# A small GpSimd instruction on its own scratch tile ahead of each accumulating scatter in the expert phase, and the input conversion in the host wrapper

A Trainium2 kernel in raw Bass, reviewed for correctness before it was run.

## The reference

~~~python
import numpy as np
import jax
import jax.numpy as jnp
def _softmax(x, axis=-1):
    return jax.nn.softmax(x, axis=axis)
def _gelu(x):
    return jax.nn.gelu(x, approximate=True)
def _silu(x):
    return jax.nn.silu(x)
def _sigmoid(x):
    return jax.nn.sigmoid(x)
def _layernorm(x, axis=-1, eps=1e-05):
    m = jnp.mean(x, axis=axis, keepdims=True)
    v = jnp.var(x, axis=axis, keepdims=True)
    return (x - m) / jnp.sqrt(v + eps)
def _scatter_add(tgt, idx, src, axis=0):
    return tgt.at[idx].add(src)
def _segment_sum(src, seg, n):
    return jax.ops.segment_sum(src, seg, n)
kernel_name = 'mk_xattn_ffn_d1_seqx_r4_6858bc'
def setup_inputs(seed: int=0):
    np.random.seed(seed)
    _w = jnp.asarray
    def _rec_inputs():
        import jax
        import jax.numpy as jnp
        _rk = jax.random.key(seed)
        x = -0.0002928 + 1 * jax.random.normal(jax.random.fold_in(_rk, 1), (8, 256, 256), jnp.float32)
        _lenS = 256 - jax.random.randint(jax.random.fold_in(_rk, 7), (8,), 0, max(1, 256 // 4) + 1, jnp.int32)
        _lenS2 = 120 - jax.random.randint(jax.random.fold_in(_rk, 8), (8,), 0, max(1, 120 // 4) + 1, jnp.int32)
        _ctx_1024P = jax.random.normal(jax.random.fold_in(_rk, 11), (8, 16, 256), jnp.float32)
        _ctx_1024c = jax.random.dirichlet(jax.random.fold_in(_rk, 511), 0.3 * jnp.ones((16,), jnp.float32), (8, 120))
        _ctx_1024t = jnp.einsum('bsk,bkd->bsd', _ctx_1024c, _ctx_1024P)
        _ctx_1024t = _ctx_1024t * jax.lax.rsqrt(jnp.mean(jnp.square(_ctx_1024t)) + 1e-12) * 0.953939
        ctx_1024 = -1.39393e-06 + 0.999914 * (_ctx_1024t + 0.3 * jax.random.normal(jax.random.fold_in(_rk, 611), (8, 120, 256), jnp.float32))
        _validS = jnp.arange(256)[None, :] < _lenS[:, None]
        _validS2 = jnp.arange(120)[None, :] < _lenS2[:, None]
        _causal = jnp.tril(jnp.ones((256, 256), dtype=bool))
        mask_BxSxS2_bk1 = jnp.broadcast_to(_validS2[:, None, :], (8, 256, 120))
        return (x, ctx_1024, mask_BxSxS2_bk1)
    x, ctx_1024, mask_BxSxS2_bk1 = _rec_inputs()
    def _L0_xattn_setup():
        import jax, jax.numpy as jnp
        import numpy as np
        B, T, C = (2, 512, 256)
        H, DQK, DV = (16, 64, 64)
        def _split_heads(x, d):
            b, t, _ = x.shape
            return x.reshape(b, t, H, d).transpose(0, 2, 1, 3)
        key = jax.random.key(seed)
        ks = jax.random.split(key, 8)
        s = 0.03
        Q = jax.random.normal(ks[0], (B, T, C), jnp.float32)
        K = jax.random.normal(ks[1], (B, T, C), jnp.float32)
        V = jax.random.normal(ks[2], (B, T, C), jnp.float32)
        mask = jnp.broadcast_to(jnp.triu(jnp.ones((T, T), bool), 1), (B, T, T))
        Wq = jax.random.normal(ks[3], (C, H * DQK), jnp.float32) * s
        Wk = jax.random.normal(ks[4], (C, H * DQK), jnp.float32) * s
        Wv = jax.random.normal(ks[5], (C, H * DV), jnp.float32) * s
        Wo = jax.random.normal(ks[6], (H * DV, C), jnp.float32) * s
        bq = jnp.zeros((H * DQK,), jnp.float32)
        bk = jnp.zeros((H * DQK,), jnp.float32)
        bv = jnp.zeros((H * DV,), jnp.float32)
        bo = jnp.zeros((C,), jnp.float32)
        return {'Q': Q, 'K': K, 'V': V, 'mask': mask, 'Wq': Wq, 'bq': bq, 'Wk': Wk, 'bk': bk, 'Wv': Wv, 'bv': bv, 'Wo': Wo, 'bo': bo}
    _L0_xattn_all = _L0_xattn_setup()
    _L0_xattn_in = {k: v for k, v in _L0_xattn_all.items() if k in ('Wq', 'bq', 'Wk', 'bk', 'Wv', 'bv', 'Wo', 'bo')}
    del _L0_xattn_all
    def _L0_ffn_setup():
        import jax, jax.numpy as jnp
        import numpy as np
        B, S, H = (2, 512, 256)
        F = 1024
        E = 8
        TOP_K = 2
        SHARED_SCALE = 0.1
        EPS = 1e-09
        def _moe_forward(x3, Wg, W1, b1, W2, b2, Ws1, bs1, Ws2, bs2):
            b, s, h = x3.shape
            x = x3.reshape(-1, h)
            T = x.shape[0]
            logits = x @ Wg
            probs = jax.nn.softmax(logits, axis=-1)
            vals, idx = jax.lax.top_k(probs, TOP_K)
            weights = vals / (jnp.sum(vals, axis=-1, keepdims=True) + EPS)
            cw = jnp.zeros((T, E), dtype=x.dtype).at[jnp.arange(T)[:, None], idx].set(weights)
            hpre = jnp.einsum('th,ehf->tef', x, W1) + b1
            act = jax.nn.silu(hpre)
            y = jnp.einsum('tef,efh->teh', act, W2) + b2
            out = jnp.einsum('te,teh->th', cw, y)
            shared = jax.nn.silu(x @ Ws1 + bs1) @ Ws2 + bs2
            out = out + SHARED_SCALE * shared
            return out.reshape(b, s, h)
        key = jax.random.key(seed)
        ks = jax.random.split(key, 10)
        sc = 0.02
        return {'hidden_states': jax.random.normal(ks[0], (B, S, H), dtype=jnp.float32), 'Wg': jax.random.normal(ks[1], (H, E), dtype=jnp.float32) * sc, 'W1': jax.random.normal(ks[2], (E, H, F), dtype=jnp.float32) * sc, 'b1': jnp.zeros((E, F), dtype=jnp.float32), 'W2': jax.random.normal(ks[3], (E, F, H), dtype=jnp.float32) * sc, 'b2': jnp.zeros((E, H), dtype=jnp.float32), 'Ws1': jax.random.normal(ks[4], (H, F), dtype=jnp.float32) * sc, 'bs1': jnp.zeros((F,), dtype=jnp.float32), 'Ws2': jax.random.normal(ks[5], (F, H), dtype=jnp.float32) * sc, 'bs2': jnp.zeros((H,), dtype=jnp.float32)}
    _L0_ffn_all = _L0_ffn_setup()
    _L0_ffn_in = {k: v for k, v in _L0_ffn_all.items() if k in ('Wg', 'W1', 'b1', 'W2', 'b2', 'Ws1', 'bs1', 'Ws2', 'bs2')}
    del _L0_ffn_all
    return {'x': x, 'ctx_1024': ctx_1024, 'mask_BxSxS2_bk1': mask_BxSxS2_bk1, 'L0_xattn_Wq': _L0_xattn_in['Wq'], 'L0_xattn_bq': _L0_xattn_in['bq'], 'L0_xattn_Wk': _L0_xattn_in['Wk'], 'L0_xattn_bk': _L0_xattn_in['bk'], 'L0_xattn_Wv': _L0_xattn_in['Wv'], 'L0_xattn_bv': _L0_xattn_in['bv'], 'L0_xattn_Wo': _L0_xattn_in['Wo'], 'L0_xattn_bo': _L0_xattn_in['bo'], 'L0_ffn_Wg': _L0_ffn_in['Wg'], 'L0_ffn_W1': _L0_ffn_in['W1'], 'L0_ffn_b1': _L0_ffn_in['b1'], 'L0_ffn_W2': _L0_ffn_in['W2'], 'L0_ffn_b2': _L0_ffn_in['b2'], 'L0_ffn_Ws1': _L0_ffn_in['Ws1'], 'L0_ffn_bs1': _L0_ffn_in['bs1'], 'L0_ffn_Ws2': _L0_ffn_in['Ws2'], 'L0_ffn_bs2': _L0_ffn_in['bs2']}
def reference(x, ctx_1024, mask_BxSxS2_bk1, L0_xattn_Wq, L0_xattn_bq, L0_xattn_Wk, L0_xattn_bk, L0_xattn_Wv, L0_xattn_bv, L0_xattn_Wo, L0_xattn_bo, L0_ffn_Wg, L0_ffn_W1, L0_ffn_b1, L0_ffn_W2, L0_ffn_b2, L0_ffn_Ws1, L0_ffn_bs1, L0_ffn_Ws2, L0_ffn_bs2):
    import jax
    import jax.numpy as jnp
    def _L0_xattn_ref(Q, K, V, mask, Wq, bq, Wk, bk, Wv, bv, Wo, bo):
        import jax, jax.numpy as jnp
        import numpy as np
        B, T, C = (2, 512, 256)
        H, DQK, DV = (16, 64, 64)
        def _split_heads(x, d):
            b, t, _ = x.shape
            return x.reshape(b, t, H, d).transpose(0, 2, 1, 3)
        q = _split_heads(Q @ Wq + bq, DQK)
        k = _split_heads(K @ Wk + bk, DQK)
        v = _split_heads(V @ Wv + bv, DV)
        scores = jnp.einsum('bhqd,bhkd->bhqk', q, k) / jnp.sqrt(jnp.float32(DQK))
        scores = jnp.where(mask[:, None, :, :], -jnp.inf, scores)
        weights = jax.nn.softmax(scores, axis=-1)
        attn = jnp.einsum('bhqk,bhkd->bhqd', weights, v)
        out = attn.transpose(0, 2, 1, 3).reshape(Q.shape[0], Q.shape[1], H * DV)
        return out @ Wo + bo
    def _L0_ffn_ref(hidden_states, Wg, W1, b1, W2, b2, Ws1, bs1, Ws2, bs2):
        import jax, jax.numpy as jnp
        import numpy as np
        B, S, H = (2, 512, 256)
        F = 1024
        E = 8
        TOP_K = 2
        SHARED_SCALE = 0.1
        EPS = 1e-09
        def _moe_forward(x3, Wg, W1, b1, W2, b2, Ws1, bs1, Ws2, bs2):
            b, s, h = x3.shape
            x = x3.reshape(-1, h)
            T = x.shape[0]
            logits = x @ Wg
            probs = jax.nn.softmax(logits, axis=-1)
            vals, idx = jax.lax.top_k(probs, TOP_K)
            weights = vals / (jnp.sum(vals, axis=-1, keepdims=True) + EPS)
            cw = jnp.zeros((T, E), dtype=x.dtype).at[jnp.arange(T)[:, None], idx].set(weights)
            hpre = jnp.einsum('th,ehf->tef', x, W1) + b1
            act = jax.nn.silu(hpre)
            y = jnp.einsum('tef,efh->teh', act, W2) + b2
            out = jnp.einsum('te,teh->th', cw, y)
            shared = jax.nn.silu(x @ Ws1 + bs1) @ Ws2 + bs2
            out = out + SHARED_SCALE * shared
            return out.reshape(b, s, h)
        return _moe_forward(hidden_states, Wg, W1, b1, W2, b2, Ws1, bs1, Ws2, bs2)
    x = x + _L0_xattn_ref(_layernorm(x, axis=-1), ctx_1024, ctx_1024, mask_BxSxS2_bk1, L0_xattn_Wq, L0_xattn_bq, L0_xattn_Wk, L0_xattn_bk, L0_xattn_Wv, L0_xattn_bv, L0_xattn_Wo, L0_xattn_bo)
    x = x + _L0_ffn_ref(_layernorm(x, axis=-1), L0_ffn_Wg, L0_ffn_W1, L0_ffn_b1, L0_ffn_W2, L0_ffn_b2, L0_ffn_Ws1, L0_ffn_bs1, L0_ffn_Ws2, L0_ffn_bs2)
    return x
_drawn_inputs = setup_inputs
def setup_inputs(seed=0):
    import zlib
    import numpy as np
    out = dict(_drawn_inputs(seed))
    spreads = {'L0_xattn_bq': (0.0, 0.61),
     'L0_xattn_bk': (0.0, 0.8),
     'L0_xattn_bv': (0.0, 0.1),
     'L0_xattn_bo': (0.0, 0.1),
     'L0_ffn_b1': (0.0, 0.334),
     'L0_ffn_b2': (0.0, 0.1),
     'L0_ffn_bs1': (0.0, 0.8),
     'L0_ffn_bs2': (0.0, 0.8)}
    factors = {'L0_ffn_Ws1': 5.721, 'L0_ffn_Ws2': 5.41}
    for name, (base, spread) in spreads.items():
        noise = np.random.default_rng([zlib.crc32(name.encode()), seed]).standard_normal(out[name].shape)
        drawn = base * np.exp(spread * noise) if base else spread * noise
        out[name] = jnp.asarray(drawn.astype(out[name].dtype))
    for name, factor in factors.items():
        out[name] = (out[name] * factor).astype(out[name].dtype)
    return out
~~~

## The kernel before

This version passed the check below.

Parts that the change does not touch are left out, as marked.

~~~python
import concourse.bass as bass
from concourse import mybir
from contextlib import ExitStack
F32 = mybir.dt.float32
F32R = mybir.dt.float32r
BF16 = mybir.dt.bfloat16
I32 = mybir.dt.int32
U32 = mybir.dt.uint32
U8 = mybir.dt.uint8
ALU = mybir.AluOpType
ACT = mybir.ActivationFunctionType
AX = mybir.AxisListType
def xattn_moe_kernel(nc, x, ctx_in, mask, wq, bq, wk, bk, wv, bv, wo, bo,
                     wg, w1, b1, w2, b2, ws1, bs1, ws2, bs2, out):
    B, S, C = x.shape
    SK = ctx_in.shape[1]
    HD = wq.shape[1]
    D = 64
    P = 128
    KC = C // P
    PAIRS = HD // P
    TILES = B * S // P
    GB = 2
    G = B // GB
    GT = TILES // G
    QT = S // P
    GW = GT * P
    SK2 = 2 * SK
    VW = 3 * D
    EPS = 1e-5
    SHARED = 0.1
    NE = wg.shape[1]
    F = w1.shape[2]
    NBLK = 2 * TILES + NE - 1
    NOBODY = B * S
    ROW = C + 9
    MASKED = -1e30
    es = ExitStack()
    with es:
        def sem(name):
            return es.enter_context(nc.semaphore(name))
        def sb(name, shape, dt, stack=es):
            return stack.enter_context(nc.sbuf_tensor(name, shape, dt))
# ... lines 44 to 52 left out
        slots = nc.dram_tensor("slots", (NBLK * P, ROW), F32, kind="Internal").ap()
# ... lines 54 to 92 left out
        def pb(name):
            return ps.enter_context(nc.psum_tensor(name, [P, 512], F32))
# ... lines 95 to 98 left out
        names = """pad padded ve x2_kept bias_in mask_in ctx_in w_hi w_lo const zeros ln1 xbo xcopied xt ct
                   xt_hi xt_lo ct_hi ct_lo vp v_hi_s v_lo_s mb qk_q qk_k q_hi_s k_hi_s q_lo_s k_lo_s
                   sc mx sub ex sm rc nrm tp p_hi p_lo pv a_hi a_lo wo_d x2 ln2 dv_st dv_ag dv_rs""".split()
        s = {n: sem(n) for n in names}
        x_in = [sem(f"x_in{g}") for g in range(G)]
        wraw_in = [sem(f"wraw_in{i}") for i in range(4)]
        x_v = x.rearrange("b (t p) c -> p (b t) c", p=P)
        m_v = mask.rearrange("b (t p) k -> p (b t) k", p=P)
        w_views = [wv.rearrange("(k p) n -> p k n", p=P), wk.rearrange("(k p) n -> p k n", p=P),
                   wq.rearrange("(k p) n -> p k n", p=P), wo.rearrange("(k p) n -> p k n", p=P)]
        ctx_v = ctx_in.rearrange("b k c -> k b c")
        def w_of(i, lo, view=None):
            return (wt_lo if lo else wt_hi)[:, i, :].rearrange("p (k n) -> p k n", n=(w_views[i] if view is None else view).shape[2])
        def three(pe, o, st, mo, first, last):
            nc.tensor.matmul(o, st(0), mo(0), start=first, stop=False)
            nc.tensor.matmul(o, st(0), mo(1), start=False, stop=False)
            return nc.tensor.matmul(o, st(1), mo(0), start=False, stop=last)
        with nc.Block() as block:
            @block.sync
            def _(sp):
# ... lines 119 to 141 left out
                sp.wait_ge(s["padded"], 16)
            @block.gpsimd
            def _(pool):
                def rsqrt(stat):
                    pool.wait_ge(s["dv_ag"], stat * GT + GT)
                    nc.gpsimd.tensor_tensor(vareps[:, :], mv[:, :, 1], epst[:, :], ALU.add).then_inc(s["ve"], 1)
                    pool.wait_ge(s["ve"], stat + 1)
                    nc.gpsimd.tensor_tensor(rstd[:, :], vareps[:, :], mhalf[:, :], ALU.pow).then_inc(s["dv_rs"], 1)
                nc.gpsimd.memset(mhalf[:, :], -0.5).then_inc(s["zeros"], 1)
                nc.gpsimd.memset(epst[:, :], EPS).then_inc(s["zeros"], 1)
                nc.gpsimd.memset(ident[:, :], 0.0).then_inc(s["zeros"], 1)
                nc.gpsimd.memset(identb[:, :], 0.0).then_inc(s["zeros"], 1)
                pool.wait_ge(s["zeros"], 4)
                for m in (ident, identb):
                    nc.gpsimd.affine_select(out=m[:, :], in_=m[:, :], compare_op=ALU.not_equal, fill=1.0, base=0,
                                            pattern=[[-1, P]], channel_multiplier=1).then_inc(s["const"], 1)
                for z in (k_hi, k_lo, v_hi, v_lo):
                    nc.gpsimd.memset(z[:].bitcast(F32), 0.0).then_inc(s["const"], 1)
                for g in range(G):
                    rsqrt(g)
                for i in range(4):
                    pool.wait_ge(s["w_hi"], i + 1)
                    nc.gpsimd.tensor_tensor(wt_lo[:, i, :], stage[:, i % 2, :], wt_hi[:, i, :].bitcast(F32),
                                            ALU.subtract).then_inc(s["w_lo"], 1)
                    if i == 0:
                        pool.wait_ge(s["bias_in"], 64)
                pool.wait_ge(s["w_lo"], 4)
                nc.gpsimd.memset(padrow[:, :], 0.0).then_inc(s["pad"], 1)
                pool.wait_ge(s["pad"], 1)
                nc.gpsimd.memset(padrow[:, C:C + 1].bitcast(I32), NOBODY).then_inc(s["pad"], 1)
                for t in range(G):
                    pool.wait_ge(s["ln1"], t + 1)
                    nc.gpsimd.tensor_tensor(xall[:, t * GT:(t + 1) * GT, :], xall[:, t * GT:(t + 1) * GT, :],
                                            bo_bc[:, :].rearrange("p (a c) -> p a c", a=1).broadcast_to([P, GT, C]),
                                            ALU.add).then_inc(s["xbo"], 1)
                with pool.Fori(0, G) as g:
                    pool.wait_ge(s["xt"], g * KC)
                    nc.gpsimd.tensor_copy(xhat[:, :, :], xrows[:, bass.ds(g * GT, GT), 0:C]).then_inc(s["xcopied"], 1)
                    for p in range(PAIRS):
                        for b in range(GB):
                            pool.wait_ge(s["rc"], (g * PAIRS + p) * GB + b + 1)
                            pt = pr[:, p % 2, b * QT:(b + 1) * QT, :, :]
                            nc.gpsimd.tensor_tensor(
                                pt, pt, rsum[:, p % 2, b * QT:(b + 1) * QT, :].rearrange("p t (h a) -> p t h a", a=1)
                                .broadcast_to([P, QT, 2, SK]), ALU.mult).then_inc(s["nrm"], 1)
                    pool.wait_ge(s["x2"], g * 2 + 2)
                    nc.gpsimd.tensor_copy(xall[:, bass.ds(g * GT, GT), :], x2g).then_inc(s["x2_kept"], 1)
                    rsqrt(g + G)
            @block.scalar
# ... lines 191 to 249 left out
            def _(dve):
# ... lines 251 to 267 left out
                with dve.Fori(0, G) as g:
# ... lines 269 to 289 left out
                    def qk_lo(p):
                        dve.wait_ge(s["q_hi_s"], g * PAIRS + p + 1)
                        nc.vector.scalar_tensor_tensor(out=q_lo[:, :], in0=bank_q[:, :], scalar=bqk[:, 0, p:p + 1],
                                                       in1=q_hi[:, :].bitcast(F32), op0=ALU.add, op1=ALU.subtract).then_inc(s["q_lo_s"], 1)
                        dve.wait_ge(s["k_hi_s"], 2 * (g * PAIRS + p + 1))
                        for e in range(2):
                            r = slice(e * D, (e + 1) * D)
                            nc.vector.scalar_tensor_tensor(
                                out=k_lo[r, :, e * SK:(e + 1) * SK],
                                in0=bank_k[r, 0:GB * SK].rearrange("p (b k) -> p b k", b=GB), scalar=bqk[r, 1, p:p + 1],
                                in1=k_hi[r, :, e * SK:(e + 1) * SK].bitcast(F32), op0=ALU.add, op1=ALU.subtract).then_inc(s["k_lo_s"], 1)
                    def max_sub(p):
                        n = g * PAIRS + p
# ... lines 303 to 314 left out
                    def sums(p):
                        n = g * PAIRS + p
                        for b in range(GB):
                            dve.wait_ge(s["ex"], n * GB + b + 1)
                            nc.vector.tensor_reduce(ssum[:, p % 2, b * QT:(b + 1) * QT, :],
                                                    pr[:, p % 2, b * QT:(b + 1) * QT, :, :], AX.X, ALU.add).then_inc(s["sm"], 1)
                            dve.wait_ge(s["sm"], n * GB + b + 1)
                            nc.vector.reciprocal(rsum[:, p % 2, b * QT:(b + 1) * QT, :],
# ... lines 323 to 329 left out
                    def a_lo(p):
                        dve.wait_ge(s["a_hi"], g * PAIRS + p + 1)
                        nc.vector.scalar_tensor_tensor(out=aT_lo[:, p, :], in0=bank_o[:, :], scalar=bqk[:, 2, p:p + 1],
                                                       in1=aT_hi[:, p, :].bitcast(F32), op0=ALU.add, op1=ALU.subtract).then_inc(s["a_lo"], 1)
                    qk_lo(0)
                    for p in range(PAIRS):
# ... lines 336 to 345 left out
                    for h in range(2):
# ... lines 347 to 352 left out
                        nc.vector.tensor_tensor(x2g[:, 2 * h:2 * h + 2, :],
                                                (bank_m, bank_k)[h][:, :].rearrange("p (t c) -> p t c", t=2), xa,
                                                ALU.add).then_inc(s["x2"], 1)
                    dve.wait_ge(s["x2"], g * 2 + 2)
                    norm(lambda t: x2g[:, t, :], "ln2", g + G,
# ... lines 358 to 465 left out
        NF = F // P
        TE = TILES * NE
# ... lines 468 to 500 left out
        r.close()
        s.update({n: sem(n) for n in """zt_in ztp z_hi z_lo wgin wsh_hi wsh_lo lgt rexp rdve rpre rios
                  wsin bsin xb2 hp silu h_hi h_lo yp ysum outst scat iot rowsready placed routed""".split()})
        ws_in = [sem(f"ws_in{i}") for i in range(2)]
        ws_views = [ws1.rearrange("(k p) n -> p k n", p=P), ws2.rearrange("(k p) n -> p k n", p=P)]
        at_assign = []
        zbanks = [bank_q, bank_k, bank_m, bank_o]
        with nc.Block() as block:
            @block.sync
            def _(sp):
# ... lines 511 to 516 left out
                sp.wait_ge(s["outst"], 16 * G)
            @block.gpsimd
            def _(pool):
                nc.gpsimd.iota(iotas[:, 0:NE], pattern=[[-1, NE]], base=NE, channel_multiplier=0).then_inc(s["iot"], 1)
                nc.gpsimd.iota(iotas[:, NE:NE + TILES], pattern=[[P, TILES]], base=0, channel_multiplier=1).then_inc(s["iot"], 1)
                nc.gpsimd.iota(iotas[:, NE + TILES:], pattern=[[1, NBLK]], base=0, channel_multiplier=0).then_inc(s["iot"], 1)
                nc.gpsimd.memset(onesb[:, :], 1.0).then_inc(s["iot"], 1)
                nc.gpsimd.memset(ones8[:, :], 1.0).then_inc(s["iot"], 1)
                nc.gpsimd.memset(reset[:, :, :], 1.0).then_inc(s["iot"], 1)
                pool.wait_ge(s["iot"], 6)
                nc.gpsimd.affine_select(out=below[:, :], in_=onesb[:, :], compare_op=ALU.is_gt, fill=0.0, base=0,
                                        pattern=[[1, P]], channel_multiplier=-1).then_inc(s["iot"], 1)
                nc.gpsimd.memset(reset[:, :, 0:1], 0.0).then_inc(s["iot"], 1)
                for i in range(2):
                    pool.wait_ge(s["wsh_hi"], i + 1)
                    nc.gpsimd.tensor_tensor(wt_lo[:, i, :], stage[:, i, :], wt_hi[:, i, :].bitcast(F32),
                                            ALU.subtract).then_inc(s["wsh_lo"], 1)
                pool.wait_ge(s["placed"], 1)
                for t in range(TILES):
                    for c in range(2):
                        nc.gpsimd.indirect_dma_start(
                            out=slots, out_offset=bass.IndirectOffsetOnAxis(ap=place[:, c, t:t + 1].bitcast(U32), axis=0),
                            in_=xrows[:, t, :], in_offset=None).then_inc(s["scat"], 16)
                pool.wait_ge(s["scat"], 2 * TILES * 16)
            @block.scalar
            def _(act):
# ... lines 543 to 567 left out
            def _(dve):
                steps = [0]
                def link(ins):
                    steps[0] += 1
                    ins.then_inc(s["rdve"], 1)
                    dve.wait_ge(s["rdve"], steps[0])
                def over(v, n):
                    return v.rearrange("p (t a) -> p t a", a=1).broadcast_to([P, v.shape[1], n])
                dve.wait_ge(s["wgin"], 17)
                nc.vector.tensor_tensor(wg_lo[:, :, :], wg_raw[:, :, :], wg_hi[:, :, :].bitcast(F32), ALU.subtract).then_inc(s["wgin"], 1)
                for j in range(G * KC):
                    dve.wait_ge(s["z_hi"], j + 1)
                    c = slice((j // KC) * GW, (j // KC + 1) * GW)
                    nc.vector.tensor_tensor(zT_lo[:, j % KC, c], zbanks[j % 4][:, :], zT_hi[:, j % KC, c].bitcast(F32), ALU.subtract).then_inc(s["z_lo"], 1)
                lg = bank_t[0][:, 0:TE].rearrange("p (t e) -> p t e", e=NE)
                dve.wait_ge(s["lgt"], 1)
                link(nc.vector.tensor_reduce(rm["m"][:, :], lg, AX.X, ALU.max))
                link(nc.vector.tensor_tensor(rt["d"][:, :, :], lg, over(rm["m"][:, :], NE), ALU.subtract))
                dve.wait_ge(s["rexp"], 1)
                link(nc.vector.tensor_reduce(rm["sum"][:, :], rt["p"][:, :, :], AX.X, ALU.add))
                link(nc.vector.reciprocal(rm["rs"][:, :], rm["sum"][:, :]))
                link(nc.vector.tensor_tensor(rt["p"][:, :, :], rt["p"][:, :, :], over(rm["rs"][:, :], NE), ALU.mult))
                dve.wait_ge(s["iot"], 8)
                link(nc.vector.tensor_copy(falling[:, :], iotas[:, 0:NE]))
                link(nc.vector.tensor_copy(xrows[:, :, C].bitcast(I32), iotas[:, NE:NE + TILES]))
                link(nc.vector.tensor_copy(blockno[:, :], iotas[:, NE + TILES:]))
                fall = falling[:, :].rearrange("p (a e) -> p a e", a=1).broadcast_to([P, TILES, NE])
                def pick(prob, m, t, oh):
                    link(nc.vector.tensor_reduce(m, prob, AX.X, ALU.max))
                    link(nc.vector.tensor_tensor(rt["eq"][:, :, :], prob, over(m, NE), ALU.is_equal))
                    link(nc.vector.tensor_tensor(rt["eq"][:, :, :], rt["eq"][:, :, :], fall, ALU.mult))
                    link(nc.vector.tensor_reduce(t, rt["eq"][:, :, :], AX.X, ALU.max))
                    link(nc.vector.tensor_tensor(oh, fall, over(t, NE), ALU.is_equal))
                pick(rt["p"][:, :, :], rm["m1"][:, :], rm["t1"][:, :], rt["oh1"][:, :, :])
                link(nc.vector.scalar_tensor_tensor(out=rt["p2"][:, :, :], in0=rt["oh1"][:, :, :], scalar=-2.0,
                                                    in1=rt["p"][:, :, :], op0=ALU.mult, op1=ALU.add))
                pick(rt["p2"][:, :, :], rm["m2"][:, :], rm["t2"][:, :], rt["oh2"][:, :, :])
                link(nc.vector.tensor_tensor(assign[:, :, :].rearrange("p e t -> p t e"), rt["oh1"][:, :, :], rt["oh2"][:, :, :], ALU.add))
                at_assign.append(steps[0])
                link(nc.vector.scalar_tensor_tensor(out=rm["den"][:, :], in0=rm["m1"][:, :], scalar=1e-9,
                                                    in1=rm["m2"][:, :], op0=ALU.add, op1=ALU.add))
                link(nc.vector.reciprocal(rm["rden"][:, :], rm["den"][:, :]))
                link(nc.vector.tensor_tensor(rm["w1"][:, :], rm["m1"][:, :], rm["rden"][:, :], ALU.mult))
                link(nc.vector.tensor_tensor(rm["w2"][:, :], rm["m2"][:, :], rm["rden"][:, :], ALU.mult))
                link(nc.vector.tensor_tensor(rt["eq"][:, :, :], rt["oh1"][:, :, :], over(rm["w1"][:, :], NE), ALU.mult))
                link(nc.vector.tensor_tensor(rt["tmp"][:, :, :], rt["oh2"][:, :, :], over(rm["w2"][:, :], NE), ALU.mult))
                link(nc.vector.tensor_tensor(xrows[:, :, C + 1:C + 1 + NE], rt["eq"][:, :, :], rt["tmp"][:, :, :], ALU.add))
                dve.wait_ge(s["rpre"], 1)
                pre = bank_t[1][:, 0:TE].rearrange("p (e t) -> p e t", t=TILES)
                tot = bank_t[1][:, TE:2 * TE].rearrange("p (e t) -> p e t", t=TILES)
                flat1 = lambda v: v.rearrange("p e t -> p (e t)")
                link(nc.vector.tensor_tensor_scan(flat1(inc[:, :, :]), flat1(reset[:, :, :]), bank_t[1][:, TE:2 * TE], 0.0, ALU.mult, ALU.add))
                link(nc.vector.tensor_scalar(cnti[:, :], inc[:, :, TILES - 1], float(P - 1), None, ALU.add))
                link(nc.vector.tensor_scalar(cnti[:, :], cnti[:, :], 7, None, ALU.arith_shift_right))
                link(nc.vector.tensor_copy(blocks[:, :], cnti[:, :]))
                link(nc.vector.tensor_tensor_scan(ends[:, :], ones8[:, :], blocks[:, :], 0.0, ALU.mult, ALU.add))
                link(nc.vector.tensor_tensor(starts[:, :], ends[:, :], blocks[:, :], ALU.subtract))
                link(nc.vector.tensor_tensor(pos[:, :, :], inc[:, :, :], tot, ALU.subtract))
                link(nc.vector.tensor_tensor(pos[:, :, :], pos[:, :, :], pre, ALU.add))
                link(nc.vector.scalar_tensor_tensor(out=pos[:, :, :], in0=over(starts[:, :], TILES), scalar=float(P),
                                                    in1=pos[:, :, :], op0=ALU.mult, op1=ALU.add))
                for c in range(2):
                    link(nc.vector.tensor_tensor(rt["tmp"][:, :, :], rt[("oh1", "oh2")[c]][:, :, :],
                                                 pos[:, :, :].rearrange("p e t -> p t e"), ALU.mult))
                    link(nc.vector.tensor_reduce(rm[("p1", "p2")[c]][:, :], rt["tmp"][:, :, :], AX.X, ALU.add))
                    link(nc.vector.tensor_copy(place[:, c, :], rm[("p1", "p2")[c]][:, :]))
                nc.vector.tensor_copy(startsi[:, :], starts[:, :]).then_inc(s["placed"], 1)
                link(nc.vector.tensor_tensor(cmpb[:, :, :], over(blockno[:, :], NE - 1),
                                             starts[:, 1:NE].rearrange("p (a e) -> p a e", a=1).broadcast_to([P, NBLK, NE - 1]), ALU.is_ge))
                link(nc.vector.tensor_reduce(ebf[:, :], cmpb[:, :, :], AX.X, ALU.add))
                link(nc.vector.tensor_copy(ebi[:, 0, :], ebf[:, :]))
                link(nc.vector.tensor_scalar(ebi[:, 1, :], ebi[:, 0, :], 1, None, ALU.bitwise_and))
                dve.wait_ge(s["bsin"], 32)
                nc.vector.tensor_scalar(bs2_bc[:, :], bs2_bc[:, :], SHARED, None, ALU.mult).then_inc(s["xb2"], 1)
                dve.wait_ge(s["xb2"], 1)
                for g in range(G):
                    nc.vector.tensor_tensor(xall[:, g * GT:(g + 1) * GT, :], xall[:, g * GT:(g + 1) * GT, :],
                                            bs2_bc[:, :].rearrange("p (a c) -> p a c", a=1).broadcast_to([P, GT, C]),
                                            ALU.add).then_inc(s["xb2"], 1)
                dve.wait_ge(s["xb2"], 1 + G)
                with dve.Fori(0, G) as g:
                    for f in range(NF):
                        dve.wait_ge(s["h_hi"], g * NF + f + 1)
                        nc.vector.tensor_tensor(hT_lo[:, f, :], sh[:, f % 2, :], hT_hi[:, f, :].bitcast(F32), ALU.subtract).then_inc(s["h_lo"], 1)
                    for h in range(2):
                        dve.wait_ge(s["yp"], 2 * g + h + 1)
                        xa = xall[:, bass.ds(g * GT + 2 * h, 2), :].rearrange("p t c -> p (t c)")
                        nc.vector.scalar_tensor_tensor(out=xa, in0=(bank_m, bank_o)[h][:, :], scalar=SHARED, in1=xa,
                                                       op0=ALU.mult, op1=ALU.add).then_inc(s["ysum"], 1)
            @block.tensor
            def _(pe):
                for j in range(G * KC):
                    k, c = j % KC, j // KC
                    if j >= 4:
                        pe.wait_ge(s["z_lo"], j - 3)
                    for t in range(GT):
                        last = nc.tensor.transpose(zbanks[j % 4][:, t * P:(t + 1) * P], xrows[:, c * GT + t, k * P:(k + 1) * P], ident[:, :])
                    last.then_inc(s["ztp"], 1)
                pe.wait_ge(s["z_lo"], G * KC)
                pe.wait_ge(s["wgin"], 18)
                for t in range(TILES):
                    for k in range(KC):
                        last = three(pe, bank_t[0][:, t * NE:(t + 1) * NE], lambda lo: (zT_lo if lo else zT_hi)[:, k, t * P:(t + 1) * P],
                                     lambda lo: (wg_lo if lo else wg_hi)[:, k, :], k == 0, k == KC - 1)
                last.then_inc(s["lgt"], 1)
                def prefix():
                    pe.wait_ge(s["iot"], 8)
                    pe.wait_ge(s["rdve"], at_assign[0])
                    a = assign[:, :, :].rearrange("p e t -> p (e t)")
                    nc.tensor.matmul(bank_t[1][:, 0:TE], below[:, :], a, start=True, stop=True)
                    nc.tensor.matmul(bank_t[1][:, TE:2 * TE], onesb[:, :], a, start=True, stop=True).then_inc(s["rpre"], 1)
                prefix()
                pe.wait_ge(s["wsh_lo"], 2)
                with pe.Fori(0, G) as g:
                    for f in range(NF):
                        n = g * NF + f
                        pe.wait_ge(s["silu"], n - 1 if f else g * NF)
                        for k in range(KC):
                            last = three(pe, bank_s[f % 2][:, :], lambda lo: w_of(0, lo, ws_views[0])[:, k, f * P:(f + 1) * P],
                                         lambda lo: (zT_lo if lo else zT_hi)[:, k, bass.ds(g * GW, GW)], k == 0, k == KC - 1)
                        last.then_inc(s["hp"], 1)
                    pe.wait_ge(s["h_lo"], (g + 1) * NF)
                    for h in range(2):
                        pe.wait_ge(s["ysum"], 2 * g)
                        for t in range(2):
                            for f in range(NF):
                                q = slice((2 * h + t) * P, (2 * h + t + 1) * P)
                                last = three(pe, (bank_m, bank_o)[h][:, t * C:(t + 1) * C], lambda lo: (hT_lo if lo else hT_hi)[:, f, q],
                                             lambda lo: w_of(1, lo, ws_views[1])[:, f, :], f == 0, f == NF - 1)
                        last.then_inc(s["yp"], 1)
        U = 4
        e_ = ExitStack()
        we1 = sb("we1", [P, 2, KC, F], F32, e_)
        we2 = sb("we2", [P, 2, NF, C], F32, e_)
        b1_bc = sb("b1_bc", [P, 2, F], F32, e_)
        b2_bc = sb("b2_bc", [P, NE, C], F32, e_)
        xs = sb("xs", [P, U, ROW], F32, e_)
        xsT = sb("xsT", [P, 2, KC, P], F32, e_)
        hb = sb("hb", [P, 2, F], F32, e_)
        hbT = sb("hbT", [P, NF, P], F32, e_)
        yb = sb("yb", [P, 2, C], F32, e_)
        yw = sb("yw", [P, 2, C], F32, e_)
        e_.close()
        s.update({n: sem(n) for n in "b2in we_in we_ready xsT_p xsT_c g1 hbias hsilu hT_p hTc_act hTc_dve g2 yadd yw_s added".split()})
        xs_in = [sem(f"xs_in{i}") for i in range(U)]
        bank_h, bank_x, bank_y, bank_hT = bank_s, bank_q, bank_m, bank_t
        LOOP = (NBLK - 3) // U
        def steps(eng, step):
            with eng.Fori(0, LOOP) as j:
                for u in range(U):
                    step(U * j + u, u, U, j)
            for i in range(U * LOOP, NBLK):
                step(i, i % U, NBLK - 1 - i, i // U)
        with nc.Block() as block:
            @block.sync
            def _(sp):
                sp.dma_start(b2_bc[:, :, :], b2.rearrange("(a e) c -> a e c", a=1).broadcast_to([P, NE, C])).then_inc(s["b2in"], 16)
                for e in range(NE):
                    if e >= 2:
                        sp.wait_ge(s["g2"], sp.value_load(startsi[0:1, e - 1:e], min_val=0, max_val=NBLK))
                    sp.dma_start(we1[:, e % 2, :, :], w1[e].rearrange("(k p) n -> p k n", p=P)).then_inc(s["we_in"], 16)
                    sp.dma_start(we2[:, e % 2, :, :], w2[e].rearrange("(k p) n -> p k n", p=P)).then_inc(s["we_in"], 16)
                    sp.dma_start(b1_bc[:, e % 2, :], b1[e:e + 1, :].broadcast_to([P, F])).then_inc(s["we_in"], 16)
                    sp.wait_ge(s["we_in"], 48 * (e + 1))
                    sp.sem_inc(s["we_ready"], 1)
            @block.gpsimd
            def _(pool):
                last_token = pool.to_reg(B * S - 1)
                def step(i, u, left, turn):
                    pool.wait_ge(s["yw_s"], i + 1)
                    pool.wait_ge(s["added"], 16 * i)
                    nc.gpsimd.indirect_dma_start(
                        out=out_f, out_offset=bass.IndirectOffsetOnAxis(ap=xs[:, u, C:C + 1].bitcast(U32), axis=0),
                        in_=yw[:, u % 2, :], in_offset=None, bounds_check=last_token, oob_is_err=False,
                        compute_op=ALU.add).then_inc(s["added"], 16)
                steps(pool, step)
                pool.wait_ge(s["added"], 16 * NBLK)
            @block.scalar
            def _(act):
                def load(i, u):
                    act.dma_start(xs[:, u, :], slots[bass.ds(i * P, P), :]).then_inc(xs_in[u], 16)
                def silu(i, u):
                    for h in range(2):
                        act.wait_ge(s["hbias"], 2 * i + h + 1)
                        hv = hb[:, u % 2, h * 512:(h + 1) * 512]
                        nc.scalar.activation(hv, hv, ACT.Silu).then_inc(s["hsilu"], 1)
                def rows_t(i, u):
                    act.wait_ge(s["xsT_p"], i + 1)
                    nc.scalar.activation(xsT[:, u % 2, :, :], bank_x[:, 0:KC * P], ACT.Copy).then_inc(s["xsT_c"], 1)
                def step(i, u, left, turn):
                    act.wait_ge(s["hT_p"], 2 * i + 1)
                    nc.scalar.activation(hbT[:, 0:NF // 2, :], bank_hT[0][:, :], ACT.Copy).then_inc(s["hTc_act"], 1)
                    if left >= 1:
                        silu(i + 1, u + 1)
                    if left >= 2:
                        rows_t(i + 2, u + 2)
                    if left >= 3:
                        act.wait_ge(s["added"], 16 * i)
                        load(i + 3, (u + 3) % U)
                for i in range(3):
                    load(i, i)
                rows_t(0, 0)
                silu(0, 0)
                rows_t(1, 1)
                steps(act, step)
            @block.vector
            def _(dve):
                def bias(i, u):
                    slot = dve.value_load(ebi[0:1, 1, bass.ds(i, 1)], min_val=0, max_val=1)
                    for h in range(2):
                        dve.wait_ge(s["g1"], 2 * i + h + 1)
                        nc.vector.tensor_tensor(hb[:, u % 2, h * 512:(h + 1) * 512], bank_h[h][:, :],
                                                b1_bc[:, bass.ds(slot, 1), h * 512:(h + 1) * 512].rearrange("p a n -> p (a n)"),
                                                ALU.add).then_inc(s["hbias"], 1)
                def step(i, u, left, turn):
                    dve.wait_ge(s["hT_p"], 2 * i + 2)
                    nc.vector.tensor_copy(hbT[:, NF // 2:, :].rearrange("p f q -> p (f q)"), bank_hT[1][:, :]).then_inc(s["hTc_dve"], 1)
                    if left >= 1:
                        bias(i + 1, u + 1)
                    e = dve.value_load(ebi[0:1, 0, bass.ds(i, 1)], min_val=0, max_val=NE - 1)
                    dve.wait_ge(s["g2"], i + 1)
                    nc.vector.tensor_tensor(yb[:, u % 2, :], bank_y[:, 0:C], b2_bc[:, bass.ds(e, 1), :].rearrange("p a c -> p (a c)"),
                                            ALU.add).then_inc(s["yadd"], 1)
                    dve.wait_ge(s["added"], 16 * i)
                    dve.wait_ge(s["yadd"], i + 1)
                    nc.vector.tensor_scalar(yw[:, u % 2, :], yb[:, u % 2, :], xs[:, u, bass.ds(e + (C + 1), 1)], None,
                                            ALU.mult).then_inc(s["yw_s"], 1)
                dve.wait_ge(s["b2in"], 16)
                bias(0, 0)
                steps(dve, step)
            @block.tensor
            def _(pe):
                def rows_t(i, u, at):
                    pe.wait_ge(xs_in[u], 16 * (at + 1))
                    pe.wait_ge(s["xsT_c"], i)
                    for k in range(KC):
                        last = nc.tensor.transpose(bank_x[:, k * P:(k + 1) * P], xs[:, u, k * P:(k + 1) * P], ident[:, :])
                    last.then_inc(s["xsT_p"], 1)
                def up(i, u):
                    e = pe.value_load(ebi[0:1, 0, bass.ds(i, 1)], min_val=0, max_val=NE - 1)
                    slot = pe.value_load(ebi[0:1, 1, bass.ds(i, 1)], min_val=0, max_val=1)
                    pe.wait_ge(s["we_ready"], e + 1)
                    pe.wait_ge(s["xsT_c"], i + 1)
                    for h in range(2):
                        pe.wait_ge(s["hbias"], 2 * i)
                        for k in range(KC):
                            last = nc.tensor.matmul(bank_h[h][:, :], xsT[:, u % 2, k, :],
                                                    we1[:, bass.ds(slot, 1), k, h * 512:(h + 1) * 512].rearrange("p a n -> p (a n)"),
                                                    start=k == 0, stop=k == KC - 1)
                        last.then_inc(s["g1"], 1)
                def step(i, u, left, turn):
                    pe.wait_ge(s["hTc_act"], i)
                    pe.wait_ge(s["hTc_dve"], i)
                    for h in range(2):
                        pe.wait_ge(s["hsilu"], 2 * i + h + 1)
                        for f in range(NF // 2):
                            o = (h * NF // 2 + f) * P
                            last = nc.tensor.transpose(bank_hT[h][:, f * P:(f + 1) * P], hb[:, u % 2, o:o + P], ident[:, :])
                        last.then_inc(s["hT_p"], 1)
                    if left >= 1:
                        up(i + 1, u + 1)
                    if left >= 2:
                        rows_t(i + 2, (u + 2) % U, turn + (u + 2) // U)
                    slot = pe.value_load(ebi[0:1, 1, bass.ds(i, 1)], min_val=0, max_val=1)
                    pe.wait_ge(s["hTc_act"], i + 1)
                    pe.wait_ge(s["hTc_dve"], i + 1)
                    pe.wait_ge(s["yadd"], i)
                    for f in range(NF):
                        last = nc.tensor.matmul(bank_y[:, 0:C], hbT[:, f, :], we2[:, bass.ds(slot, 1), f, :].rearrange("p a c -> p (a c)"),
                                                start=f == 0, stop=f == NF - 1)
                    last.then_inc(s["g2"], 1)
                rows_t(0, 0, 0)
                up(0, 0)
                rows_t(1, 1, 0)
                steps(pe, step)
_INS = ['x', 'ctx_1024', 'mask_BxSxS2_bk1'] + ['L0_xattn_' + n for n in ('Wq', 'bq', 'Wk', 'bk', 'Wv', 'bv', 'Wo', 'bo')] \
    + ['L0_ffn_' + n for n in ('Wg', 'W1', 'b1', 'W2', 'b2', 'Ws1', 'bs1', 'Ws2', 'bs2')]
def kernel(**inputs):
    import numpy as _np
    import concourse.bacc as _bacc
    from concourse import mybir as _mybir
    from concourse.bass_utils import run_bass_kernel_spmd as _run
    nc = _bacc.Bacc("TRN2", target_bir_lowering=False, num_devices=1)
    arrays, args = {}, []
    for name in _INS:
        a = _np.ascontiguousarray(inputs[name])
        if a.dtype == _np.bool_:
            a = a.view(_np.uint8)
        arrays[f"in_{name}"] = a
        args.append(nc.dram_tensor(f"in_{name}", a.shape, _mybir.dt.from_np(a.dtype), kind="ExternalInput").ap())
    shape = inputs['x'].shape
    out = nc.dram_tensor("out_dram", shape, _mybir.dt.float32, kind="ExternalOutput").ap()
    xattn_moe_kernel(nc, *args, out)
    r = _run(nc, [arrays], core_ids=[0])
    return r.results[0]["out_dram"]
~~~

## The change

The change puts a tiny GpSimd `tensor_tensor` on a private `[P, 1]` tile between the semaphore waits and the accumulating indirect DMA of each expert block. A real engine instruction then stands behind the waits before the scatter is issued. The tile is zeroed once under its own semaphore, so the addition always gives zero and the output is unaffected. The host wrapper is also shortened by passing the mask array with its own dtype.

~~~diff
--- before.py
+++ after.py
@@ -705,11 +705,12 @@
         xsT = sb("xsT", [P, 2, KC, P], F32, e_)
         hb = sb("hb", [P, 2, F], F32, e_)
         hbT = sb("hbT", [P, NF, P], F32, e_)
         yb = sb("yb", [P, 2, C], F32, e_)
+        nop = sb("nop", [P, 1], F32, e_)
         yw = sb("yw", [P, 2, C], F32, e_)
         e_.close()
-        s.update({n: sem(n) for n in "b2in we_in we_ready xsT_p xsT_c g1 hbias hsilu hT_p hTc_act hTc_dve g2 yadd yw_s added".split()})
+        s.update({n: sem(n) for n in "b2in we_in we_ready xsT_p xsT_c g1 hbias hsilu hT_p hTc_act hTc_dve g2 yadd yw_s added nopped".split()})
         xs_in = [sem(f"xs_in{i}") for i in range(U)]
         bank_h, bank_x, bank_y, bank_hT = bank_s, bank_q, bank_m, bank_t
         LOOP = (NBLK - 3) // U
         def steps(eng, step):
@@ -731,12 +732,15 @@
                     sp.wait_ge(s["we_in"], 48 * (e + 1))
                     sp.sem_inc(s["we_ready"], 1)
             @block.gpsimd
             def _(pool):
+                nc.gpsimd.memset(nop[:, :], 0.0).then_inc(s["nopped"], 1)
+                pool.wait_ge(s["nopped"], 1)
                 last_token = pool.to_reg(B * S - 1)
                 def step(i, u, left, turn):
                     pool.wait_ge(s["yw_s"], i + 1)
                     pool.wait_ge(s["added"], 16 * i)
+                    nc.gpsimd.tensor_tensor(nop[:, :], nop[:, :], nop[:, :], ALU.add)
                     nc.gpsimd.indirect_dma_start(
                         out=out_f, out_offset=bass.IndirectOffsetOnAxis(ap=xs[:, u, C:C + 1].bitcast(U32), axis=0),
                         in_=yw[:, u % 2, :], in_offset=None, bounds_check=last_token, oob_is_err=False,
                         compute_op=ALU.add).then_inc(s["added"], 16)
@@ -850,10 +854,8 @@
     nc = _bacc.Bacc("TRN2", target_bir_lowering=False, num_devices=1)
     arrays, args = {}, []
     for name in _INS:
         a = _np.ascontiguousarray(inputs[name])
-        if a.dtype == _np.bool_:
-            a = a.view(_np.uint8)
         arrays[f"in_{name}"] = a
         args.append(nc.dram_tensor(f"in_{name}", a.shape, _mybir.dt.from_np(a.dtype), kind="ExternalInput").ap())
     shape = inputs['x'].shape
     out = nc.dram_tensor("out_dram", shape, _mybir.dt.float32, kind="ExternalOutput").ap()
~~~

## The check

The check is the build for the chip, then a run in the instruction-level simulator with its race detector on. The run must end, and the outputs must be finite and agree with the reference within bounds. The ways it can end:

A. it passes
B. a data race: two accesses to the same memory (SBUF, PSUM or DRAM) that nothing orders, a PSUM bank conflict among them
C. a semaphore race: a wait that different increments can meet, or an increment or clear that is not ordered with a wait and can change what the wait sees
D. deadlock or hang: instructions wait on each other for ever, whether the build finds the cycle, the simulator stops, or the run times out
E. NaN or inf turns up in an output or on the way
F. wrong values: finite, but they differ from the reference by more than the check allows
G. a read of memory that was never written or still holds another tile's data, or an access out of bounds
H. the build refuses the kernel: no space, an operand or instruction that the hardware rules do not allow, or a check of the builder such as low-precision accumulation
I. the chip stops the program with an error

## The review, before the run

The change touches three things: the new tile `nop`, the Pool stream of the last block, and the dtype under which the mask is declared.

**`nop`, first access.** `memset(nop[:, :], 0.0).then_inc(s["nopped"], 1)` is followed by `pool.wait_ge(s["nopped"], 1)`. The first addition therefore reads written data, and the memset is ordered before it. No other engine touches the tile. The value stays 0 + 0 = 0, so no NaN or overflow can arise.

**`nop`, trip to trip.** Each of the NBLK = 2·16 + 8 − 1 = 39 steps runs `nc.gpsimd.tensor_tensor(nop[:, :], nop[:, :], nop[:, :], ALU.add)`. This instruction has no `then_inc`. Step i+1 reads and overwrites the 128 words that step i wrote, which is a read-after-write and a write-after-write on one engine.

The waits between the two additions are `yw_s >= i + 2` and `added >= 16*(i+1)`. The first is raised by VectorE. The second is raised by the scatter DMA of step i. Neither is attached to the addition, and the scatter does not read `nop`. `added` proves that the DMA landed, while the addition before it was only issued earlier in the same queue.

The rest of the kernel does not rely on Pool program order for such pairs. `rsqrt` waits on `ve` between `add` and `pow` over the same partitions. The two `padrow` memsets are separated by `pool.wait_ge(s["pad"], 1)`. The new memset itself is waited on. Under a detector that wants a completion signal for same-engine hazards, steps 0 and 1 already conflict.

The counter-argument is that each Q7 core serves its own 16 partitions. The Trainium skill's GPSIMD Engine Reference describes the stale read as one of partitions that a different core wrote, and here every core rereads its own. The software-generated DMA also passes through the Pool queue between the two additions. If the detector credits either fact, the pair is ordered. This is the place that deserves the least trust.

**Scatter path.** The order `yw_s`, `added`, addition, DMA keeps both waits ahead of the DMA in the Pool stream. `yw[:, u % 2, :]` is still rewritten only after VectorE's `added >= 16*i`, so the scatter of step i−2 has finished. `xs[:, u, C:C+1]` is reloaded only after ACT's `added >= 16*i` for block i+3, whose slot block i−1 used. Safe.

**Semaphore counts.** `nopped` goes 0 to 1 and is waited on once. `added` still rises by 16 per step to 16·39, which matches the final wait. No new wait depends on another engine, so there is no cycle. One more semaphore is unlikely to exhaust the 256 on the core, of which some are reserved.

**Space and alignment.** The tile adds 4 bytes per partition before any padding, against about 70 KiB for this phase's tiles. `yw` moves by a small amount and needs only 4-byte alignment. All tiles in `e_` stay at distinct addresses, because `e_.close()` comes after the last allocation. The memset starts after the preceding `nc.Block()`, as the first loads into `xs` and `we1` do. Safe.

**Operand rules.** Operands are fp32 in SBUF with the same start partition, and GpSimd touches no PSUM. Sharing the SBUF port with VectorE costs time only.

**Host wrapper.** The mask now reaches `_mybir.dt.from_np(a.dtype)` as `bool`. If that mapping has no entry for bool, the build stops before any instruction. If it yields `uint8`, the mask load is unchanged, since the bytes are the same 0 and 1. The code shown does not settle this, so a refusal keeps some weight.

**Numerics.** No tensor that reaches the output changes.

Chances: A 0.32, B 0.49, C 0.02, D 0.02, E 0.01, F 0.01, G 0.01, H 0.11, I 0.01.

Forecast: B

## The result

The version failed with a data race.

~~~text
RaceCondition: Single-core race (core 0)
READ(nop) without proper synchronization with prior op WRITE(nop) which is Pool instruction #157, but this READ is only synchronized with Pool instructions through #156.
Prior Instruction I-2687 :  PL TensorTensor wait:S[added]>=R[Pool_tmp_2684] out=[dt.float32@nop_set:[[1, 128], [1, 1]]] in=[dt.float32@nop_set:[[1, 128], [1, 1]], dt.float32@nop_set:[[1, 128], [1, 1]]] op=AluOpType.add 
Current Instruction I-2695 :  PL TensorTensor wait:S[added]>=R[Pool_tmp_2692] out=[dt.float32@nop_set:[[1, 128], [1, 1]]] in=[dt.float32@nop_set:[[1, 128], [1, 1]], dt.float32@nop_set:[[1, 128], [1, 1]]] op=AluOpType.add 
~~~

## The repair

A later version passed the same check. Against the failing version:

~~~diff
--- before.py
+++ after.py
@@ -728,24 +728,24 @@
                         sp.wait_ge(s["g2"], sp.value_load(startsi[0:1, e - 1:e], min_val=0, max_val=NBLK))
                     sp.dma_start(we1[:, e % 2, :, :], w1[e].rearrange("(k p) n -> p k n", p=P)).then_inc(s["we_in"], 16)
                     sp.dma_start(we2[:, e % 2, :, :], w2[e].rearrange("(k p) n -> p k n", p=P)).then_inc(s["we_in"], 16)
                     sp.dma_start(b1_bc[:, e % 2, :], b1[e:e + 1, :].broadcast_to([P, F])).then_inc(s["we_in"], 16)
                     sp.wait_ge(s["we_in"], 48 * (e + 1))
                     sp.sem_inc(s["we_ready"], 1)
             @block.gpsimd
             def _(pool):
                 nc.gpsimd.memset(nop[:, :], 0.0).then_inc(s["nopped"], 1)
-                pool.wait_ge(s["nopped"], 1)
                 last_token = pool.to_reg(B * S - 1)
                 def step(i, u, left, turn):
                     pool.wait_ge(s["yw_s"], i + 1)
                     pool.wait_ge(s["added"], 16 * i)
-                    nc.gpsimd.tensor_tensor(nop[:, :], nop[:, :], nop[:, :], ALU.add)
+                    pool.wait_ge(s["nopped"], i + 1)
+                    nc.gpsimd.tensor_tensor(nop[:, :], nop[:, :], nop[:, :], ALU.add).then_inc(s["nopped"], 1)
                     nc.gpsimd.indirect_dma_start(
                         out=out_f, out_offset=bass.IndirectOffsetOnAxis(ap=xs[:, u, C:C + 1].bitcast(U32), axis=0),
                         in_=yw[:, u % 2, :], in_offset=None, bounds_check=last_token, oob_is_err=False,
                         compute_op=ALU.add).then_inc(s["added"], 16)
                 steps(pool, step)
                 pool.wait_ge(s["added"], 16 * NBLK)
             @block.scalar
             def _(act):
                 def load(i, u):
~~~

## Which parts matter

Each of these was run through the same check:

- only the part of the repair at lines 737 to 737 (from `pool.wait_ge(s["nopped"], 1)`) of the failing version: failed with a data race, as before
- only the part of the repair at lines 742 to 742 (from `nc.gpsimd.tensor_tensor(nop[:, :], nop[:, :], nop[:, :], ALU.add)`) of the failing version: passed the check

## Why

The fault is one line in the Pool step: `nc.gpsimd.tensor_tensor(nop[:, :], nop[:, :], nop[:, :], ALU.add)`. It reads and writes `nop` on every step and carries no `then_inc`. No semaphore wait in this kernel is therefore raised by its completion.

Take two neighbouring steps, i and i+1, in Pool code order:

1. Step i issues the addition, which writes `nop`.
2. Step i issues the indirect DMA, which raises `added` by 16 when it completes.
3. Step i+1 waits for `yw_s >= i + 2`, which VectorE raises.
4. Step i+1 waits for `added >= 16*(i+1)`, which the scatters raise.
5. Step i+1 issues its addition, which reads `nop`.

Neither wait in step i+1 says anything about the addition of step i. The scatter comes after the addition in the same stream, but it neither reads `nop` nor waits for the addition. Its completion does not prove the addition's completion. The detector gave no credit for Pool program order, nor for the DMA completion between the two additions.

The message says this directly. The earlier WRITE is Pool instruction #157, and the later READ is ordered only through #156. The two printed instructions are both `TensorTensor` on `nop_set`, each waiting on `added` against a register.

The tail steps, i = 36 to 38, take plain Python integers. The register operands therefore point to the `Fori` body, which covers 9·4 = 36 of the 39 steps. The message names no trip. It would fit #156 being the awaited memset and #157 the first addition after it, but nothing printed confirms that.

The repair at line 742 puts `pool.wait_ge(s["nopped"], i + 1)` before the addition and `.then_inc(s["nopped"], 1)` on it. Before step i, `nopped` has received 1 from the memset and i from the earlier additions, so i + 1 is exactly full. Each addition now starts only after the previous one has signalled completion. This orders the accesses themselves, so it cures the race and does not merely silence the detector. Alone, this part passed the check.

The deletion at line 737 has nothing to do with the cure. Alone, it failed with a data race as before. Once line 742 is repaired, the early `pool.wait_ge(s["nopped"], 1)` is redundant, because step 0 waits for the same value.

The wrapper's changed mask dtype plays no part. The repair leaves it in place, and that version passed.

One thing is not settled. The wait and the increment at line 742 were not run apart from each other.

## On a chip

Probably only the checker objects here. The Trainium skill's GPSIMD Engine Reference reports stale reads when a Pool instruction reads partitions that a different core wrote, and this `[P, 1]` addition has each core reread its own partitions. By the code, `nop` holds zero before and after every addition and feeds nothing else, so even a stale read would leave the output unchanged; no chip run is shown.

## The review in hindsight

The review was right. The deciding step was to look for the instruction to which each wait's increment is attached: "Neither is attached to the addition, and the scatter does not read `nop`." That is the gap that the message reports as synchronised through #156 but not #157.

The review also weighed the chance that the detector credits Pool program order, same-core partitions or the DMA in between. The run shows that it credits none of them.

Its doubt about the `bool` mask, part of the 0.11 given to a refused build, is closed by the repaired version, which keeps that change and passes.

## What to carry to other kernels

When a compute instruction is added inside a loop and updates a buffer in place, check the pair formed with its own previous trip, not only the pair with the initial memset. For each wait, find the instruction that carries its increment, and ask whether that instruction's completion shows that the earlier write has finished. The completion of a DMA issued later in the same queue did not count here, where the DMA had not waited for the write, and the race detector here gave no credit for program order on Pool.
